# A change to a kernel

A Trainium2 kernel in raw Bass. Each change is traced through the code before it is run; then its result is given, and at the end why.

## The inputs

The reference program's inputs, by name, type and shape:

~~~text
x: float32 [1250, 768]
src: int32 [20000]
dst: int32 [20000]
L0_gnn_W1: float32 [768, 768]
L0_gnn_att_src1: float32 [768]
L0_gnn_att_dst1: float32 [768]
L0_gnn_b1: float32 [768]
L0_gnn_W2: float32 [768, 768]
L0_gnn_att_src2: float32 [768]
L0_gnn_att_dst2: float32 [768]
L0_gnn_b2: float32 [768]
L1_gnn_W1: float32 [768, 2048]
L1_gnn_a1_src: float32 [4, 512]
L1_gnn_a1_dst: float32 [4, 512]
L1_gnn_b1: float32 [2048]
L1_gnn_W2: float32 [2048, 768]
L1_gnn_a2_src: float32 [1, 768]
L1_gnn_a2_dst: float32 [1, 768]
L1_gnn_b2: float32 [768]
~~~

## The kernel

This version passes the check below. Parts that the changes do not touch are left out, as marked.

~~~python
import concourse.bass as bass
from concourse import mybir
from contextlib import ExitStack
N, E, D, HEADS, HID = 1250, 20000, 768, 4, 512
T = 125
NT = N // T
PAIRS = NT // 2
KD = D // 128
KH = HID // 128
HALF = D // 2
CP = 2 * T
CH = 4
# ... lines 13 to 17 left out
AC = 2 * HEADS
HW0, HW1 = D + 2, HID + 2
NATT = 3 + HEADS
LAST = NATT - 1
def gnn(nc, x, src, dst, W1a, s1a, d1a, b1a, W2a, s2a, d2a, b2a, W1b, s1b, d1b, b1b, W2b, s2b, d2b, b2b, out):
# ... lines 23 to 26 left out
    with ctx:
# ... lines 28 to 35 left out
        x1_dram = nc.dram_tensor("x1_dram", (N, D), f32).ap()
        CT = sb("CT", [128, NT * N], u16)
        mask = sb("mask", [128, 2, N], bf16)
        tr_hi = sb("tr_hi", [128, 2, KD, T], f32r)
        tr_lo = sb("tr_lo", [128, 2, KD, T], f32r)
# ... lines 41 to 49 left out
        wb = sb("wb", [128, 2 * KD * (HID + AC) + KH * (D + 2)], f32r)
# ... lines 51 to 55 left out
        wc_raw = sb("wc_raw", [128, KD * (2 + AC)], f32)
        acol = sb("acol", [128, 3, NT, 2 * HEADS], f32)
# ... lines 58 to 72 left out
        WA, WB, WC = KD * (D + 2), KD * (HID + AC), KH * (D + 2)
        w0_hi = wb[:, 0:WA].rearrange("p (k f) -> p k f", f=D + 2)
        w0_lo = wb[:, WA:2 * WA].rearrange("p (k f) -> p k f", f=D + 2)
        w1_hi = wb[:, 0:WB].rearrange("p (k f) -> p k f", f=HID + AC)
        w1_lo = wb[:, WB:2 * WB].rearrange("p (k f) -> p k f", f=HID + AC)
# ... lines 78 to 106 left out
        s_wst, s_att, s_whi, s_wlo, s_wcol, s_wcs, s_hcol = (pair("s_wst"), sem("s_att"), sem("s_whi"), sem("s_wlo"), sem("s_wcol"),
                                                                 sem("s_wcs"), sem("s_hcol"))
        s_nat, s_tr, s_thi, s_tlo, s_tuse = pair("s_nat"), sem("s_tr"), sem("s_thi"), sem("s_tlo"), sem("s_tuse")
# ... lines 110 to 117 left out
        s_sum, s_mean, s_sq, s_var, s_pow, s_fin, s_xst = (sem("s_sum"), sem("s_mean"), sem("s_sq"), sem("s_var"),
                                                           sem("s_pow"), sem("s_fin"), pair("s_xst"))
        FINAL = (1, LAST)
        def head(j): return j - 2 if 2 <= j < LAST else None
        def h_phase(j): return j not in FINAL
        def hw(j): return HID if head(j) is not None else D
        def ky(j): return KH if head(j) is not None else KD
        def tb(j): return 0 if j == 0 else 2 * NT + 2 * NT * head(j)
        def tg(j): return tb(j) + NT
        def ob(j): return {0: 0, 1: 2 * NT, LAST: 3 * NT + 2 * NT * HEADS}[j] if head(j) is None else 3 * NT + 2 * NT * head(j)
        def og(j): return ob(j) + (NT if h_phase(j) else 0)
        def ahead(j): return j > 2 and j != LAST
        def rounds_before(j, i, v): return (PAIRS + 1) * j + (v if isinstance(i, int) and i == 0 else i + 1)
        def hh(j): return j * NT
        def h2b(j): return 0 if j == 0 else (1 + head(j)) * NT
        AS = {j: acol[0:T, min(j, 1) if j < 2 else (1 if j < LAST else 2), :, :] for j in range(NATT)}
        AS[0], AS[1] = acol[0:T, 0, :, 0:2], acol[0:T, 0, :, 2:4]
        AS[LAST] = acol[0:T, 2, :, 0:2]
        def as_of(j): return AS[j][:, :, 0 if head(j) is None else 2 * head(j)]
        def ad_of(j): return AS[j][:, :, 1 if head(j) is None else 2 * head(j) + 1]
        events = []
        def event(key, w, n, k0, c0, width, hi=None, lo=None, att=None, raw=None, ring=True):
            prev = events[-1] if events else None
            e = dict(key=key, w=w, n=n, k0=k0, c0=c0, width=width, hi=hi, lo=lo, att=att, raw=raw, ring=ring, prev=prev,
                     first=sum(e["n"] for e in events),
                     att_first=sum(1 for e in events if e["att"]),
                     col_first=sum(2 * e["n"] for e in events if e["att"]),
                     hi_first=sum(e["n"] for e in events if e["hi"] is not None),
                     own_first=sum(e["n"] for e in events if e["att"] and e["hi"] is not None),
                     slot_first=[sum(e["n"] // 2 if e["ring"] else e["n"] * (1 - q) for e in events) for q in range(2)])
            events.append(e)
        RAW1 = 2 * KD
        def att1(g):
            event("W1b_att%d" % g, W1b, KD, 0, HID * g, HID, att=(s1b, d1b, g), raw=lambda c: RAW1 + AC * c + 2 * g)
        event("W1a", W1a, KD, 0, 0, D, w0_hi, w0_lo, (s1a, d1a, None))
        att1(1)
        event("W2a_att", W2a, KD, 0, 0, D, att=(s2a, d2a, None), raw=lambda c: 2 * c)
# ... lines 155 to 168 stand in the diff
                AT["G", 2 + g] = (None, "W1b%d" % (g + 1), None)
        def weights_at(chunk, phase, j, i, u, points=(0, 1, 2), halves=False):
            at = AT.get((phase, j))
            if isinstance(at, str):
                if 1 in points and (u == 1 or halves) and not (isinstance(i, int) and i == PAIRS - 1):
                    chunk(at, i, None, *((u,) if halves else ()))
            elif at:
                if not isinstance(i, int):
                    if 1 in points:
                        chunk(at[1], i - 1, u)
# ... lines 179 to 187 stand in the diff
            if key == "W1a": return 0
            if key == "W2a": return NT
            if key == "W1b0": return 2 * NT
            g = int(key[3:])
            return 2 * NT + 2 * NT * g if key.startswith("W2b") else 2 * NT + 2 * NT * (g - 1) + NT
        BIAS = [b1a, b2a] + [b1b] * HEADS + [b2b]
        ROUNDS = [(0, 4), (4, 4), (8, 2)]
        NROW = len(ROUNDS)
        def rl_final(j): return 0 if j == 1 else HEADS * PAIRS
        def rl_head(j): return head(j) * PAIRS
        BACK = [stage[0:T, 0, :], stage[0:T, 1, :], attv[0:T, 0, :], attv[0:T, 1, :], nat[0:T, 0, :], nat[0:T, 1, :]]
        def back(t): return ring[0:T, t % 2, :] if t >= NT - 2 else BACK[t % len(BACK)]
        def back_loads(j, t): return (0 if j == 1 else 1 + (t % len(BACK) < NT - 2 - len(BACK))) + t // len(BACK) + 1
        EARLY = 3
        def hst(j): return 0 if j == 0 else (1 + head(j)) * PAIRS
        def pairs(eng, body, after_first=None, before_last=None):
            body(0)
            if after_first:
                after_first()
            with eng.Fori(1, PAIRS - 1, 1) as i:
                body(i)
            if before_last:
                before_last()
            body(PAIRS - 1)
        def rows(i, u): return bass.ds(i * CP + u * T, T)
        def tile_of(i, u): return bass.ds(2 * i + u, 1)
        block = ctx.enter_context(nc.Block())
        @block.sync
        def _(sp):
            sp.dma_start(dst_i, dst.rearrange("(c e) -> c e", e=EC)).then_inc(s_edges, 16)
            sp.dma_start(src_i, src.rearrange("(c e) -> c e", e=EC)).then_inc(s_edges, 16)
            def chunk(key, h, q):
                ev = EV[key]
                w, c = ev["width"], number(ev, h, q)
                if ev["att"] and isinstance(h, int) and c == 0:
                    vectors(ev)
                g = ev["first"] + c
                if not isinstance(h, int) or not ev["ring"] or (ev["prev"] and not ev["prev"]["ring"]):
                    sp.wait_ge(s_wlo, g)
                elif g >= 2:
                    sp.wait_ge(s_wlo, g - 1)
                rows_ = bass.ds(128 * (ev["k0"] + c), 128)
                sp.dma_start(stage[:, q or 0, 0:w], ev["w"][rows_, ev["c0"]:ev["c0"] + w]).then_inc(s_wst[q or 0], 16)
            def vectors(ev):
                va, vd, g = ev["att"]
                if ev["col_first"]:
                    sp.wait_ge(s_wcol, ev["col_first"])
                for n, v in enumerate((va, vd)):
                    row = v.rearrange("(a f) -> a f", a=1) if g is None else v[g:g + 1, :]
                    w = ev["width"]
                    sp.dma_start(attv[:, n, 0:w], row.broadcast_to([128, w])).then_inc(s_att, 16)
            def bias(j):
                if j:
                    sp.wait_ge(s_oev, og(j - 1) + NT)
                else:
                    sp.wait_ge(s_cdone, NT)
                w = hw(j)
                b = BIAS[j][w * head(j):w * (head(j) + 1)] if head(j) is not None else BIAS[j]
                sp.dma_start(brow[:, 0:w], b.rearrange("(a f) -> a f", a=1).broadcast_to([128, w])).then_inc(s_b, 16)
            def mask_load(j, i, u):
                if not (isinstance(i, int) and j == 0 and i == 0):
                    sp.wait_ge(s_mx, NT * j + 2 * i + u - 1)
                sp.dma_start(mask[0:T, u, :], mask_dram[rows(i, u), :]).then_inc(s_ml[u], 16)
            for c in range(KD):
                chunk("W1a", c // 2, c % 2)
            for t in range(NT):
                sp.wait_ge(s_mk, t + 1)
                sp.dma_start(mask_dram[T * t:T * (t + 1), :], mask[0:T, t % 2, :]).then_inc(s_mst[t % 2], 16)
            for u in range(2):
                sp.wait_ge(s_mst[u], 16 * PAIRS)
            sp.wait_ge(s_ctev, 3 * NT)
# ... lines 259 to 265 stand in the diff
                    sp.wait_ge(s_split, NT * (j == LAST) + t - len(BACK) + 1)
                sp.dma_start(back(t), h2_dram[T * t:T * (t + 1), :]).then_inc(s_back[t % len(BACK)], 16)
            def vectors_before_loop(phase, j):
                at = AT.get((phase, j))
                if at and not isinstance(at, str) and at[1] and EV[at[1]]["att"]:
                    vectors(EV[at[1]])
            for j in range(NATT):
                def in_h(i):
                    for u in range(2):
                        if ahead(j):
                            mask_load(j, i, u)
                    for u in range(2):
                        weights_at(chunk, "H", j, i, u)
                def in_g(i):
                    for u in range(2):
                        if not ahead(j) and not (isinstance(i, int) and i == PAIRS - 1):
                            mask_load(j, i + 1, u)
                    for u in range(2):
                        weights_at(chunk, "G", j, i, u)
                if h_phase(j):
                    pairs(sp, in_h, lambda: vectors_before_loop("H", j))
                for u in range(2):
                    if not ahead(j):
                        mask_load(j, 0, u)
                if j in FINAL:
                    for t in range(4):
                        load_back(j, t)
                bias(j)
                if j in FINAL:
                    for t in range(4, NT - 2):
                        load_back(j, t)
                pairs(sp, in_g, lambda: vectors_before_loop("G", j))
            for u in range(2):
                sp.wait_ge(s_hst[u], 16 * (1 + HEADS) * PAIRS)
                sp.wait_ge(s_xst[u], 16 * 2 * PAIRS)
        @block.gpsimd
        def _(pool):
            g = nc.gpsimd
            g.memset(ident[:, :], 0.0).then_inc(s_iota, 1)
            g.memset(edge[0:NT, 20:30], 1.0).then_inc(s_iota, 1)
            g.memset(ones[:, :], 1.0)
            g.memset(expo[:, :], -0.5)
            g.memset(zeros[:, :], 0.0)
            g.iota(iota[:, :], pattern=[[1, N]], base=0, channel_multiplier=0, allow_small_or_imprecise_dtypes=True)
            g.iota(selfcol[:, :], pattern=[[T, NT]], base=0, channel_multiplier=1, allow_small_or_imprecise_dtypes=True)
            g.iota(edge[:, 0:NT], pattern=[[T, NT]], base=0, channel_multiplier=0, allow_small_or_imprecise_dtypes=True)
            g.iota(edge[:, 10:11], pattern=[[1, 1]], base=-NS, channel_multiplier=1, allow_small_or_imprecise_dtypes=True)
            g.iota(edge[:, 11:12], pattern=[[1, 1]], base=1, channel_multiplier=1, allow_small_or_imprecise_dtypes=True)
            pool.wait_ge(s_iota, 2)
            g.affine_select(out=ident[:, :], in_=ident[:, :], compare_op=ALU.not_equal, fill=1.0, base=0,
                            pattern=[[-1, 128]], channel_multiplier=1)
            g.affine_select(out=edge[0:NT, 20:30], in_=edge[0:NT, 20:30], compare_op=ALU.is_gt, fill=0.0, base=0,
                            pattern=[[1, NT]], channel_multiplier=-1).then_inc(s_const, 1)
# ... lines 319 to 325 stand in the diff
                pool.dma_start(ring[0:T, u, :], h2_dram[rows(i, u), :]).then_inc(s_rl[u], 16)
            def h2_store(j, i, u):
                pool.wait_ge(s_h2ev, h2b(j) + 2 * i + u + 1)
                pool.dma_start(h2_dram[rows(i, u), :], ring[0:T, u, :]).then_inc(s_hst[u], 16)
# ... lines 330 to 340 stand in the diff
                            h2_load(j, 0, u)
                    def step(i):
                        for u in range(2):
                            if isinstance(i, int) and i == PAIRS - 1 and ahead(j + 1):
                                load_tile(x1_dram, j + 1, 0, u)
                            h2_store(j, i, u)
                            if more and not (isinstance(i, int) and i == PAIRS - 1):
                                h2_load(j, i + 1, u)
                    pairs(pool, step)
                else:
                    def res_load(i, u):
                        if isinstance(i, int) and i == 0:
                            pool.wait_ge(s_split, f + NT)
                            pool.wait_ge(s_hst[u], 16 * (hst(j - 1) + PAIRS))
                        pool.dma_start(ring[0:T, u, :], (x if j == 1 else x1_dram)[rows(i, u), :]).then_inc(s_rl[u], 16)
                    for u in range(2):
                        res_load(0, u)
                    def finish(i):
                        for u in range(2):
# ... lines 360 to 370 stand in the diff
            def chunk(key, h, q):
                ev = EV[key]
                c = number(ev, h, q)
                if ev["hi"] is None:
                    return
                if isinstance(h, int) and c == 0:
                    free(key)
                act.wait_ge(s_wst[q or 0], 16 * (ev["slot_first"][q or 0] + h + 1))
                o = ev["hi"][:, c, 0:ev["width"]] if isinstance(h, int) else \
                    ev["hi"][:, bass.ds(c, 1), 0:ev["width"]].rearrange("p a f -> p (a f)")
                a(o, stage[:, q or 0, 0:ev["width"]], ACT.Copy).then_inc(s_whi, 1)
            def free(key):
                if w_free(key):
                    act.wait_ge(s_tuse, w_free(key))
                if key == "W2b0":
                    act.wait_ge(s_agg, 2 * NT)
            def free_before_loop(phase, j):
                at = AT.get((phase, j))
                if at and not isinstance(at, str) and at[1] and EV[at[1]]["hi"] is not None:
                    free(at[1])
            def transposed(t, u, K, func, rounds=(0, 1)):
                n = K // 2
                for r in rounds:
                    act.wait_ge(s_tr, 2 * t + r + 1)
                    if r == 0 and not (isinstance(t, int) and t < 2):
                        act.wait_ge(s_tuse, t - 1)
                    a(tr_hi[:, u, n * r:n * (r + 1), :], ps_t[:, 0:n * T].rearrange("p (k n) -> p k n", n=T), func)\
                        .then_inc(s_thi, 1)
            def h_tile(j, i, u):
                t = tb(j) + 2 * i + u
                w = hw(j)
                h = h0_hi if w == D else h1_hi
                act.wait_ge(s_tuse, t + 1)
# ... lines 404 to 423 left out
            def exps(j, i, half):
                exp(j, i, 0, range(PAIRS * half, PAIRS * (half + 1)), 0, CP)
# ... lines 426 to 442 left out
            def evac(j, i, u):
# ... lines 444 to 449 left out
                elif head(j) is not None:
                    act.wait_ge(s_oev, og(j) + 2 * i + u + 1)
                    a(junk[0:T, 0:HID], nat[0:T, u, 0:HID], ACT.Exp).then_inc(s_eexp, 1)
            def aggregate(j):
                if not ahead(j):
                    pair_row(j, 0)
                    first_exps(j, 0)
                    p_high(j, 0, 0)
                    first_exps(j, 1)
                p_high(j, 0, 1)
                func = ACT.Relu if j == 0 else ACT.Copy
                def body(i):
                    peeled = isinstance(i, int)
                    more = not (peeled and i == PAIRS - 1)
                    for u, before in ((0, (i - 1, 1)), (1, (i, 0))):
                        has = not (peeled and i == 0 and u == 0)
                        tt = tg(j) + 2 * before[0] + before[1] if j not in FINAL and has else None
                        if j in FINAL:
                            if u == 0 and more:
                                pair_row(j, i + 1)
                            if has:
                                evac(j, *before)
                            if more:
                                exps(j, i + 1, u)
                            if u == 1 and more:
                                p_high(j, i + 1, 0)
                                p_high(j, i + 1, 1)
                            weights_at(chunk, "G", j, i, u)
                            continue
                        if has:
                            evac(j, *before)
                        if j == 0 and peeled and i == 0:
                            weights_at(chunk, "G", j, i, u)
                        if tt is not None:
                            transposed(tt, before[1], ky(j), func, (0,))
                        if u == 1 and more:
                            exps(j, i + 1, 1)
                        if u == 0 and more:
                            pair_row(j, i + 1)
                        if tt is not None:
# ... lines 490 to 496 stand in the diff
                            p_high(j, i + 1, 1)
                pairs(act, body, lambda: free_before_loop("G", j))
                evac(j, PAIRS - 1, 1)
                if j not in FINAL:
                    transposed(tg(j) + NT - 1, 1, ky(j), func)
            def counts_out(t):
                for r, (t0, n) in enumerate(ROUNDS):
                    rr = 3 * t + r
                    act.wait_ge(s_ctr, rr + 1)
                    a(CT3[0:T, t0:t0 + n, T * t:T * (t + 1)],
                      ps_ct[r][0:T, 0:n * T].rearrange("p (n c) -> p n c", c=T), ACT.Copy).then_inc(s_ctev, 1)
            for c in range(KD):
                chunk("W1a", c // 2, c % 2)
            for t in range(NT):
                if t >= 2:
                    act.wait_ge(s_mk, t - 1)
                act.wait_ge(s_cdone, t + 1)
                a(C[t % 2][0:T, :], ps_c[0:T, 0:N], ACT.Copy).then_inc(s_cev, 1)
                if t:
                    counts_out(t - 1)
            counts_out(NT - 1)
            for j in range(NATT):
                if h_phase(j):
                    for r in range(2):
                        transposed(tb(j), 0, KD, ACT.Copy, (r,))
                        if ahead(j):
                            row(j, r)
                    if ahead(j):
                        row(j, 2)
                    def body(i):
                        for u in range(2):
                            if not (isinstance(i, int) and i == PAIRS - 1 and u == 1):
                                transposed(tb(j) + 2 * i + u + 1, 1 - u, KD, ACT.Copy)
                            weights_at(chunk, "H", j, i, u)
                            if ahead(j) and isinstance(i, int) and i == PAIRS - 1:
# ... lines 532 to 539 left out
                            else:
                                h_tile(j, i, u)
                                if not ahead(j) and isinstance(i, int) and i == PAIRS - 1 and u == 1:
                                    row(j, 0)
                    pairs(act, body)
                    if not ahead(j):
# ... lines 546 to 554 left out
        def _(dve):
            v = nc.vector
            def chunk(key, h, q, half=None):
                ev = EV[key]
                w, c, u = ev["width"], number(ev, h, q), q or 0
                g = ev["first"] + c
                at = (lambda t, a, b: t[:, c, a:b]) if isinstance(h, int) else \
                     (lambda t, a, b: t[:, bass.ds(c, 1), a:b].rearrange("p a f -> p (a f)"))
                if ev["att"] and half != 1:
                    dve.wait_ge(s_att, 32 * (ev["att_first"] + 1))
                    for n in range(2):
                        m = ev["col_first"] + 2 * c + n
                        if n == 0:
                            dve.wait_ge(s_wst[u], 16 * (ev["slot_first"][u] + h + 1))
                            if not (isinstance(g, int) and g == 0):
                                dve.wait_ge(s_wlo, g)
                        if not (isinstance(m, int) and m == 0):
                            dve.wait_ge(s_wcol, m)
                        v.memset(started[:, 2 + n:3 + n], 0.0)
                        v.tensor_tensor_reduce(out=junk[:, 0:w], in0=stage[:, u, 0:w], in1=attv[:, n, 0:w], scale=1.0, scalar=0.0,
                                               op0=ALU.mult, op1=ALU.add, accum_out=wct[:, n:n + 1]).then_inc(s_wcol, 1)
                if half == 0:
                    return
                if ev["hi"] is not None:
                    dve.wait_ge(s_whi, ev["hi_first"] + c + 1)
                    ins = v.tensor_tensor(at(ev["lo"], 0, w), stage[:, u, 0:w], at(ev["hi"], 0, w).bitcast(f32), ALU.subtract)
                if ev["att"]:
                    dve.wait_ge(s_wcol, ev["col_first"] + 2 * c + 2)
                    if ev["hi"] is None:
                        to = ev["raw"](c)
                        ins = v.tensor_copy(wc_raw[:, bass.ds(to, 2)], wct[:, :])
                    else:
                        v.tensor_copy(at(ev["hi"], w, w + 2), wct[:, :]).then_inc(s_wcs, 1)
                        dve.wait_ge(s_wcs, ev["own_first"] + c + 1)
                        ins = v.tensor_tensor(at(ev["lo"], w, w + 2), wct[:, :], at(ev["hi"], w, w + 2).bitcast(f32), ALU.subtract)
                ins.then_inc(s_wlo, 1)
            def columns(hi, lo, w, raw, n, last, count):
                dve.wait_ge(s_wlo, done(last))
                r = wc_raw[:, raw:raw + KD * n].rearrange("p (k c) -> p k c", c=n)
                v.tensor_copy(hi[:, :, w:w + n], r).then_inc(s_hcol, 1)
                dve.wait_ge(s_hcol, count + 1)
                v.tensor_tensor(lo[:, :, w:w + n], r, hi[:, :, w:w + n].bitcast(f32), ALU.subtract).then_inc(s_hcol, 1)
# ... lines 597 to 619 left out
            def a_cols(j, where, i, u):
                if where == "H":
                    to, c, p = AS[j], (2 if j == 0 else AC), ps_o[0:T, 2 * u + 1, hw(j) // 2:hw(j) // 2 + (2 if j == 0 else AC)]
# ... lines 623 to 625 left out
                if where == "G" and head(j):
# ... lines 627 to 643 left out
            def maxes(j, i, u):
                n = NT * j + 2 * i + u
                if isinstance(i, int) and i == 0 and u == 0:
                    dve.wait_ge(s_rev, NROW * (j + 1))
                dve.wait_ge(s_ml[u], 16 * (PAIRS * j + i + 1))
                v.memset(started[0:T, u:u + 1], 0.0)
                v.tensor_tensor_reduce(out=mask[0:T, u, :], in0=arow[0:T, :], in1=mask[0:T, u, :],
                                       scale=1.0, scalar=NEG, op0=ALU.add, op1=ALU.max,
                                       accum_out=mtile[0:T, u:u + 1]).then_inc(s_mx, 1)
                if ahead(j):
                    dve.wait_ge(s_mx, n + 1)
                    v.tensor_copy(M[0:T, tile_of(i, u)], mtile[0:T, u:u + 1]).then_inc(s_mcol, 1)
            def pair_cols(j, i):
                n = 4 * (PAIRS * j + i)
                two = bass.ds(2 * i, 2)
                if ahead(j):
# ... lines 660 to 698 left out
            def args(j, i, half): arg(j, i, 0, range(PAIRS * half, PAIRS * (half + 1)), 0, CP)
            def counts(j, i, half): count(j, i, 0, range(PAIRS * half, PAIRS * (half + 1)), 0, CP)
# ... lines 701 to 707 left out
            def norm(j, i, u):
# ... lines 709 to 720 left out
                if j in FINAL and not (isinstance(i, int) and i == 0 and j == 1):
                    if not (isinstance(i, int) and i == 0):
                        dve.wait_ge(s_xst[u], 16 * (PAIRS * (j == LAST) + i))
# ... lines 724 to 741 left out
            def stage2(j, i, u):
# ... lines 743 to 746 left out
                elif head(j) is not None:
                    e = NT * (j - 2) + 2 * i + u
                    dve.wait_ge(s_eexp, e + 1)
                    v.tensor_scalar(junk[0:T, 0:HID], junk[0:T, 0:HID], 1.0, -1.0, ALU.min, ALU.add).then_inc(s_emin, 1)
                    dve.wait_ge(s_emin, e + 1)
                    v.scalar_tensor_tensor(out=nat[0:T, u, 0:HID], in0=nat[0:T, u, 0:HID], scalar=0.0, in1=junk[0:T, 0:HID],
# ... lines 753 to 756 left out
            def stage4(j, i, u):
# ... lines 758 to 761 left out
                        .then_inc(s_fin, 1)
                    return
                t = tg(j) + 2 * i + u
                dve.wait_ge(s_tuse, t + 1)
                a_cols(j, "G", i, u)
                if head(j):
                    dve.wait_ge(s_rl[u], 16 * (rl_head(j) + i + 1))
                    r3 = ring[0:T, u, :].rearrange("p (b f) -> p b f", b=2)
                    v.tensor_tensor(r3, r3, ps_h2[0:T, :, 0:HALF], ALU.add).then_inc(s_h2ev, 1)
                else:
                    if not (isinstance(i, int) and i == 0 and j == 0):
                        dve.wait_ge(s_hst[u], 16 * (hst(j) + i))
                    v.tensor_copy(ring[0:T, u, :].rearrange("p (b f) -> p b f", b=2), ps_h2[0:T, :, 0:HALF])\
                        .then_inc(s_h2ev, 1)
            def aggregate(j):
                if not ahead(j):
                    scaled(j)
                    maxes(j, 0, 0)
                    maxes(j, 0, 1)
                    pair_cols(j, 0)
                    pair_diag(j, 0)
                    split_low(j, range(EARLY, 5))
                    first_args(j, 0)
                    first_counts(j, 0)
                    if j in FINAL:
                        split_low(j, range(5, 6))
                        p_low(j, 0, 0)
                        split_low(j, range(6, NT))
                        first_args(j, 1)
                    else:
                        first_args(j, 1)
                        p_low(j, 0, 0)
                first_counts(j, 1)
                p_low(j, 0, 1)
# ... lines 796 to 801 stand in the diff
                            if u == 0 and more:
                                maxes(j, i + 1, 0)
                                maxes(j, i + 1, 1)
                                pair_cols(j, i + 1)
                                pair_diag(j, i + 1)
                            if has:
                                stage1(j, *before)
                            if not (peeled and i == 0):
                                stage4(j, *before2)
                            if more:
                                args(j, i + 1, u)
                            if has:
                                stage2(j, *before)
                            if more:
                                counts(j, i + 1, u)
                            if u == 1 and more:
                                p_low(j, i + 1, 0)
                                p_low(j, i + 1, 1)
                            weights_at(chunk, "G", j, i, u)
                            continue
                        if has:
                            stage1(j, *before)
                        if not (peeled and i == 0):
                            stage4(j, *before2)
                        if u == 0 and more and not ahead(j):
                            maxes(j, i + 1, 0)
# ... lines 828 to 861 stand in the diff
                stage2(j, PAIRS - 1, 1)
                stage3(j, PAIRS - 1, 1, (0, 1) if j == 0 else (0,))
                if j not in FINAL:
                    stage4(j, PAIRS - 1, 0)
                if j:
                    stage3(j, PAIRS - 1, 1, (1,))
                split_low(j + 1, range(EARLY))
                stage4(j, PAIRS - 1, 1)
            dve.sem_inc(s_oh, CH * NS)
            dve.wait_ge(s_edges, 32)
            v.tensor_copy(dst_f, dst_i)
            v.tensor_copy(src_f, src_i).then_inc(s_conv, 1)
            dve.wait_ge(s_conv, 1)
            v.tensor_reduce(out=edge[0:NS, 12:13], in_=dst_f, axis=AX.X, op=ALU.min)
            v.tensor_reduce(out=edge[0:NS, 13:14], in_=dst_f, axis=AX.X, op=ALU.max).then_inc(s_prep, 1)
            dve.wait_ge(s_prep, 1)
            dve.wait_ge(s_const, 1)
            ed = lambda a, b, p=NS: edge[0:p, a:b]
            v.tensor_scalar(ed(30, 40), ed(0, NT), ed(13, 14), None, ALU.is_le)
            v.tensor_scalar(ed(40, 50), ed(0, NT), float(T - 1), ed(12, 13), ALU.add, ALU.is_ge).then_inc(s_prep, 1)
            dve.wait_ge(s_prep, 2)
            v.tensor_tensor(ed(30, 40), ed(30, 40), ed(40, 50), ALU.mult).then_inc(s_prep, 1)
            dve.wait_ge(s_prep, 3)
            v.tensor_scalar(ed(40, 50), ed(30, 40), ed(10, 11), None, ALU.mult)
            v.tensor_scalar(ed(50, 60), ed(30, 40), ed(11, 12), None, ALU.mult).then_inc(s_prep, 1)
            dve.wait_ge(s_etr, 1)
            v.tensor_copy(ecol[0:T], ps_t[0:T, 0:2 * CH * NS].rearrange("p (q c) -> p q c", q=2 * CH)).then_inc(s_ecol, 1)
            dve.wait_ge(s_ltr, 1)
            ps_lim = ps_a
            v.tensor_reduce(out=ed(14, 15, NT), in_=ps_lim[0:NT, 0:NS], axis=AX.X, op=ALU.min)
            v.tensor_reduce(out=ed(15, 16, NT), in_=ps_lim[0:NT, NS:2 * NS], axis=AX.X, op=ALU.max).then_inc(s_prep, 1)
            dve.wait_ge(s_prep, 5)
            v.tensor_scalar(ed(14, 15, NT), ed(14, 15, NT), float(NS), float(NS - 1), ALU.add, ALU.min).then_inc(s_prep, 1)
# ... lines 895 to 906 left out
            for c in range(KD):
                chunk("W1a", c // 2, c % 2)
# ... lines 909 to 934 left out
            for j in range(NATT):
                if h_phase(j):
                    if j == 2:
                        dve.wait_ge(s_agg, 2 * NT)
                        v.memset(h1_hi[0:T, :, HID:HID + 2].bitcast(f32), 1.0)
                        v.memset(h1_lo[0:T, :, HID:HID + 2].bitcast(f32), 0.0).then_inc(s_ones, 1)
                    for r in range(2):
                        if ahead(j):
                            diag(j, r)
                        low(tb(j), 0, KD, False, (r,))
                    if ahead(j):
                        diag(j, 2)
                        scaled(j)
                    def body(i):
                        for u in range(2):
                            nxt = () if isinstance(i, int) and i == PAIRS - 1 and u == 1 else (0, 1)
                            low(tb(j) + 2 * i + u + 1, 1 - u, KD, False, nxt[0:1])
                            last = isinstance(i, int) and i == PAIRS - 1
                            if ahead(j) and not last:
                                maxes(j, i, u)
                            if ahead(j) and last and u == 0:
                                pair_cols(j, 0)
                                pair_diag(j, 0)
                            weights_at(chunk, "H", j, i, u, (0,))
                            low(tb(j) + 2 * i + u + 1, 1 - u, KD, False, nxt[1:2])
                            weights_at(chunk, "H", j, i, u, (1,), True)
                            if ahead(j):
                                if last and u == 0:
                                    first_args(j, 0)
                                if last and u == 1:
                                    first_counts(j, 0)
                                h_low(j, i, u)
                                if last and u == 1:
                                    p_low(j, 0, 0)
                                    first_args(j, 1)
                            else:
                                dve.wait_ge(s_hhi, hh(j) + 2 * i + u + 1)
                                a_cols(j, "H", i, u)
                                h_low(j, i, u)
                            weights_at(chunk, "H", j, i, u, (2,))
                            if not ahead(j) and last:
                                diag(j, u)
                    pairs(dve, body)
                    if not ahead(j):
                        dve.wait_ge(s_oev, ob(j) + NT)
                        diag(j, 2)
                else:
# ... lines 982 to 984 left out
                    if j == LAST:
                        dve.wait_ge(s_tuse, 2 * NT + 2 * NT * HEADS)
# ... lines 987 to 990 left out
        def _(pe):
            mm = nc.tensor.matmul
            def transposes(t, u, K, ready, r):
# ... lines 994 to 1003 left out
                ins.then_inc(s_tr, 1)
# ... lines 1005 to 1048 left out
            def y_ready(j, i, u):
                def f():
                    if head(j) is None:
                        pe.wait_ge(s_oev, og(j) + 2 * i + u + 1)
                    else:
                        pe.wait_ge(s_y, NT * head(j) + 2 * i + u + 1)
                return f
            def next_h(j, i, u, between={}):
                t = tg(j) + 2 * i + u
                pe.wait_ge(s_tlo, 2 * t + 2)
                if isinstance(i, int) and i == 0 and u == 0:
                    pe.wait_ge(s_wlo, done("W2a" if j == 0 else "W2b%d" % head(j)))
# ... lines 1061 to 1115 left out
            for j in range(NATT):
                if h_phase(j):
                    hi, lo = (w0_hi, w0_lo) if j == 0 else (w1_hi, w1_lo)
                    w = hw(j) // 2
                    parts = ((0, w), (w, 2 * w + {0: 2, 2: AC}.get(j, 0)))
                    n_nat = 0 if j == 0 else PAIRS * (1 + head(j))
                    def nat_ready(i, u):
                        return lambda: pe.wait_ge(s_nat[u], 16 * (n_nat + i + 1))
                    def h_tile(i, u):
                        t, o = tb(j) + 2 * i + u, ob(j) + 2 * i + u
                        first = isinstance(i, int) and i == 0
                        pe.wait_ge(s_tlo, 2 * t + 2)
                        if first and u == 0:
                            pe.wait_ge(s_wlo, done({0: "W1a"}.get(j, "W1b%d" % (head(j) or 0))))
# ... lines 1130 to 1133 left out
                        if not (j == 0 and first):
                            pe.wait_ge(s_oev, o - 1)
                        between = {}
                        if not (isinstance(i, int) and i == PAIRS - 1 and u == 1):
                            nxt = (i, 1) if u == 0 else (i + 1, 0)
                            between = {0: lambda: transposes(t + 1, 1 - u, KD, nat_ready(*nxt), 0),
                                       3: lambda: transposes(t + 1, 1 - u, KD, None, 1)}
                        if ahead(j) and isinstance(i, int) and i == PAIRS - 1 and u == 0:
                            between[4] = lambda: pair_row(j, 0)
                        if not ahead(j) and isinstance(i, int) and i == PAIRS - 1 and u == 1:
                            between[4] = lambda: row(j, 0)
                        product(ps_o[0:T, 2 * u:2 * u + 2], KD, u, hi, lo, parts, between)
                    for r in range(2):
                        transposes(tb(j), 0, KD, nat_ready(0, 0), r)
                        if ahead(j):
                            row(j, r)
                    if ahead(j):
# ... lines 1151 to 1154 left out
                    if ahead(j):
# ... lines 1156 to 1167 left out
                def body(i):
                    peeled = isinstance(i, int)
                    more = not (peeled and i == PAIRS - 1)
                    for u, b in ((0, (i - 1, 1)), (1, (i, 0))):
                        has = j not in FINAL and not (peeled and i == 0 and u == 0)
# ... lines 1173 to 1177 left out
                        if peeled and i == 0:
                            if u == 1:
                                between[4 if j in FINAL else 2] = lambda: pair_row(j, 1)
                        elif u == 0 and more:
                            between[5 if j in FINAL else 6] = lambda: pair_row(j, i + 1)
                        sum_tile(j, i, u, between)
                        if has and not (peeled and i == PAIRS - 1 and u == 1):
# ... lines 1185 to 1194 left out
def kernel(**inputs):
# ... lines 1196 to 1200 left out
    arrays, args = {}, []
    for name in _INS:
        a = np.ascontiguousarray(inputs[name])
        arrays["in_" + name] = a
        args.append(nc.dram_tensor("in_" + name, a.shape, mb.dt.from_np(a.dtype), kind="ExternalInput").ap())
    args.append(nc.dram_tensor("out_0", (N, D), mb.dt.float32, kind="ExternalOutput").ap())
    gnn(nc, *args)
    r = run(nc, [arrays], core_ids=[0])
    return r.results[0]["out_0"]
~~~

## The check

Each version is built for the chip and then run in the instruction-level simulator with its race detector on. The run must end, and the outputs must be finite and agree with the reference within bounds. A version can fail by a data race, a semaphore race, a deadlock, NaN or inf, wrong values, a read of memory that it has not written, or a refusal by the build. The simulator fills memory that was never written with NaN and refuses most reads of bytes that still belong to an earlier tile.

## Change 1, to the kernel above

~~~diff
--- before.py
+++ after.py
@@ -155,14 +155,14 @@
         event("W2a", W2a, KD, 0, 0, D, w0_hi, w0_lo)
         att1(2)
         att1(3)
+        att1(0)
         for g in range(HEADS):
             event("W1b%d" % g, W1b, KD, 0, HID * g, HID, w1_hi, w1_lo)
-            if g == 0:
-                att1(0)
             event("W2b%d" % g, W2b, KH, KH * g, 0, D, w2_hi, w2_lo, (s2b, d2b, 0), ring=False)
         EV = {e["key"]: e for e in events}
         def done(key): return EV[key]["first"] + EV[key]["n"]
-        AT = {("H", 0): ("W1b_att1", "W2a_att", None), ("G", 0): ("W2a", "W1b_att2", "W1b_att3"), ("G", 1): (None, "W1b0", "W1b_att0")}
+        AT = {("H", 0): ("W1b_att1", "W2a_att", None), ("G", 0): ("W2a", "W1b_att2", ("W1b_att3", "W1b_att0")),
+              ("G", 1): (None, "W1b0", None)}
         for g in range(HEADS):
             AT["H", 2 + g] = "W2b%d" % g
             if g + 1 < HEADS:
@@ -179,9 +179,10 @@
                 elif i == 0 and at[0]:
                     for c in [3 * u + point for point in points]:
                         chunk(at[0], c // 2, c % 2)
-                elif i and at[2] and u == 0:
-                    for c in [2 * point + q for point in points for q in range(2)]:
-                        chunk(at[2], c // 2, c % 2)
+                elif i and at[2]:
+                    n = 2 + u
+                    for c in [n * point + q for point in points for q in range(n) if n * point < KD]:
+                        chunk(at[2][u], c // 2, c % 2)
         def number(ev, h, q):
             return 2 * h + q if ev["ring"] else h
         def w_free(key):
@@ -259,7 +260,7 @@
             def load_back(j, t):
                 sp.wait_ge(s_hst[t % 2], 16 * (hst(j - 1) + t // 2 + 1))
                 if t == 0:
-                    sp.wait_ge(s_wlo, done("W1b_att3" if j == 1 else "W2b%d" % (HEADS - 1)))
+                    sp.wait_ge(s_wlo, done("W1b_att0" if j == 1 else "W2b%d" % (HEADS - 1)))
                 if t == 4:
                     sp.wait_ge(s_tr, 2 * (tg(j - 1) + NT))
                 if t >= len(BACK):
@@ -319,7 +320,8 @@
             def load_tile(srcd, j, i, u):
                 t = tb(j) + 2 * i + u
                 if not (j == 0 and isinstance(i, int) and i == 0):
-                    pool.wait_ge(s_tr, 2 * (t - 1))
+                    if not (j == 2 and isinstance(i, int) and i == 0):
+                        pool.wait_ge(s_tr, 2 * (t - 1))
                 pool.dma_start(nat[0:T, u, :], srcd[rows(i, u), :]).then_inc(s_nat[u], 16)
             def h2_load(j, i, u):
                 pool.wait_ge(s_hst[u], 16 * (hst(j) + i))
@@ -330,11 +332,8 @@
             for j in range(NATT):
                 f = NT * (j == LAST)
                 if h_phase(j):
-                    if j == 2:
-                        for u in range(2):
-                            pool.wait_ge(s_xst[u], 16 * PAIRS)
                     pairs(pool, lambda i: [load_tile(x if j == 0 else x1_dram, j, i, u) for u in range(2)
-                                           if not (ahead(j) and isinstance(i, int) and i == 0)])
+                                           if not (head(j) is not None and isinstance(i, int) and i == 0)])
                     more = head(j) is not None and head(j) > 0
                     if more:
                         for u in range(2):
@@ -360,11 +359,19 @@
                             n = f + 2 * i + u
                             pool.wait_ge(s_var, n + 1)
                             g.tensor_tensor(rstd[0:T, u:u + 1], col[0:T, u, 5:6], expo[0:T, :], ALU.pow).then_inc(s_pow, 1)
-                            if not (isinstance(i, int) and i == PAIRS - 1):
+                            last = isinstance(i, int) and i == PAIRS - 1
+                            if not last:
                                 res_load(i + 1, u)
+                            elif j == 1 and u == 1:
+                                next_block(0)
                             pool.wait_ge(s_fin, n + 1)
                             pool.dma_start((x1_dram if j == 1 else out)[rows(i, u), :], nat[0:T, u, :]).then_inc(s_xst[u], 16)
+                    def next_block(u):
+                        pool.wait_ge(s_xst[u], 16 * PAIRS)
+                        load_tile(x1_dram, 2, 0, u)
                     pairs(pool, finish)
+                    if j == 1:
+                        next_block(1)
         @block.scalar
         def _(act):
             a = nc.scalar.activation
@@ -490,7 +497,7 @@
                             transposed(tt, before[1], ky(j), func, (1,))
                         if not (j == 0 and peeled and i == 0):
                             weights_at(chunk, "G", j, i, u)
-                        if u == 0 and more:
+                        if u == 0 and more and not (peeled and i == 0):
                             exps(j, i + 1, 0)
                         if u == 1 and more:
                             p_high(j, i + 1, 0)
@@ -796,6 +803,7 @@
                 def body(i):
                     peeled = isinstance(i, int)
                     more = not (peeled and i == PAIRS - 1)
+                    first = peeled and i == 0
                     for u, before, before2 in ((0, (i - 1, 1), (i - 1, 0)), (1, (i, 0), (i - 1, 1))):
                         has = not (peeled and i == 0 and u == 0)
                         if j in FINAL:
@@ -828,34 +836,37 @@
                         if has:
                             stage2(j, *before)
                         if u == 1 and more:
+                            if first:
+                                args(j, i + 1, 0)
                             args(j, i + 1, 1)
                         if u == 0 and more:
                             if not ahead(j):
                                 maxes(j, i + 1, 1)
                             pair_cols(j, i + 1)
                             pair_diag(j, i + 1)
-                            if peeled and ahead(j):
-                                maxes(j, PAIRS - 1, 0)
                         weights_at(chunk, "G", j, i, u, (0,))
                         if has:
                             stage3(j, *before, (0,))
                         if u == 1 and more:
+                            if first:
+                                counts(j, i + 1, 0)
                             counts(j, i + 1, 1)
                         if has:
                             stage3(j, *before, (1,))
                         weights_at(chunk, "G", j, i, u, (1,))
-                        if u == 0 and more:
+                        if u == 0 and more and not first:
                             args(j, i + 1, 0)
                             counts(j, i + 1, 0)
                         if u == 1 and more:
                             p_low(j, i + 1, 0)
                             p_low(j, i + 1, 1)
-                            if peeled and ahead(j):
+                            if first and ahead(j):
+                                maxes(j, PAIRS - 1, 0)
                                 maxes(j, PAIRS - 1, 1)
                         weights_at(chunk, "G", j, i, u, (2,))
                 pairs(dve, body, lambda: columns(w0_hi, w0_lo, D, 0, 2, "W2a", 0) if j == 0 else None)
                 if j == 1:
-                    columns(w1_hi, w1_lo, HID, RAW1, AC, "W1b_att0", 2)
+                    columns(w1_hi, w1_lo, HID, RAW1, AC, "W1b0", 2)
                 stage1(j, PAIRS - 1, 1)
                 if j in FINAL:
                     stage4(j, PAIRS - 1, 0)
~~~

### Trace

1. Hunks in order, without judgement.
- Events: `att1(0)` moves ahead of `W1b0`. `AT["G",0][2]` becomes a pair of keys and `AT["G",1][2]` becomes None.
- `weights_at`: the last-trip branch takes `at[2][u]`, with n = 2 + u chunks per point.
- `load_back`: its t == 0 wait on `s_wlo` now names `W1b_att0`. This guards `stage` and `attv`.
- `load_tile`: for j == 2, i == 0 the `s_tr` wait is dropped. This touches `nat`.
- Pool H phase: the `s_xst` waits for j == 2 are removed, and i == 0 loads are skipped for every head.
- `finish`/`next_block`: tile 0 of block 2 is loaded at the end of j == 1 (`nat`, `s_nat`, `s_xst`).
- Scalar `aggregate`: `exps(j, i + 1, 0)` is no longer issued at peeled i == 0.
- Vector `aggregate`: for the first trip, `args` and `counts` of half 0 move from u == 0 to u == 1, and `maxes(j, PAIRS - 1, 0)` moves to u == 1. `columns` for j == 1 names `W1b0`.

2. Event numbers. KD = 6, so `first` runs W1a 0, att1 6, W2a_att 12, W2a 18, att2 24, att3 30, att0 36, W1b0 42, W2b0 48. The call order is H0: att1, W2a_att; G0: W2a, att2, att3, att0; G1: W1b0. This matches the event order. For att0, `col_first` is 60 and `att_first` is 5, so the vector loads wait for `s_wcol` 60 and the reduce waits for `s_att` 192. W1b0's `hi_first` counts only events with `hi`, and att0 has none, so it stays 12. The numbering is consistent.

3. Do the last-trip chunks cover c = 0..5 once? With u = 0, n = 2: 0,1 / 2,3 / 4,5. With u = 1, n = 3: 0,1,2 / 3,4,5, and point 2 fails `n * point < KD` because 6 < 6 is false. Only `("G", 0)` has a non-None third entry, and it is a pair, so `at[2][u]` indexes correctly. The scalar engine returns early on `if ev["hi"] is None`.

4. Can the back loads overwrite `stage` or `attv` too soon? `done("W1b_att0")` is 42, and att0's last chunk on the vector engine raises `s_wlo` to 42 after its reduces have read both buffers. W2b0's `vectors` now waits for `s_wcol` 72, which is reached already in G0, while `attv` holds back tiles in G1. However, the sync queue first executes all of G1's `mask_load` calls, which wait for `s_mx` values raised by `maxes(1, 1, ..)` and later, and those follow `split_low(j, range(6, NT))` on the vector queue. The printed order covers the reuse.

5. `columns(..., "W1b0", 2)`: `done("W1b0")` is 48, and att0's copies into `wc_raw` were counted by 42. The read finds all four heads' columns written.

6. Removed waits on the pool queue. The dropped items are `s_xst[u]` 80 for both u and `s_tr` 38/40. `next_block(0)` runs at i = 4, u = 1 and waits for `s_xst[0]` at `16 * PAIRS` = 80; that needs all five u = 0 stores, the fifth issued one step earlier. The DMA semaphore is met only at the full total, so `nat[0]` has been read and x1 rows 0..124 have landed. `next_block(1)` does the same for slot 1 after the loop, so the block-2 loads that follow are behind both. The `s_tr` value 40 was already required by `load_back` at t == 4 before `nat` was overwritten in G1. `next_block` is bound before `pairs(pool, finish)` runs.

7. Is the tile loaded twice or never? H2 now skips i = 0, and `next_block` loads it for u = 0 and 1. Heads 3 to 5 get theirs from `step`, under `ahead(j + 1)`. `nat_ready(0, u)` for j == 2 asks for 16 * (5 + 0 + 1) = 96: five loads in block 0 plus one. The count agrees.

8. Scalar hunk, run by hand for j = 0 at body(0), non-FINAL, with `more` true.
- u = 0: `pair_row(0, 1)` is issued; the new condition `u == 0 and more and not (peeled and i == 0)` is false, so `exps(0, 1, 0)` is not issued.
- u = 1: `exps(j, i + 1, 1)` issues `exps(0, 1, 1)` only, then `p_high(0, 1, 0)` and `p_high(0, 1, 1)` follow.
Is half 0 issued anywhere else? `exps(j, i, half)` covers `range(PAIRS * half, PAIRS * (half + 1))`, so half 1 covers blocks 5 to 9 only. In body(1) the calls are `exps(j, 2, ..)`. `first_exps` is for pair 0. The FINAL branch `exps(j, i + 1, u)` is skipped for j = 0. Line offsets settle that no line was added nearby: the hunk goes from 490 to 497, the same +7 as the one before it ends with, and the next from 796 to 803. So the exponentials of blocks 0 to 4 of pair 1 are never issued by the scalar engine, in every non-FINAL phase.

9. Vector side of the same trip. At u = 1 the new code issues `args(0, 1, 0)`, `args(0, 1, 1)`, then `counts(0, 1, 0)` and `counts(0, 1, 1)`, then `p_low(0, 1, 0)` and `p_low(0, 1, 1)`. The move pairs with an expected half-0 exponential at u = 1 on the scalar queue, which is absent. Middle trips keep both halves on both engines: args 0 and 1 against exps 0 and 1. Only the first trip is unbalanced, five blocks short.

10. What does the imbalance do? The bodies of `arg`, `exp` and `count` are left out, so the exact semaphore and step are not printed. The stages cross engines: vector args, scalar exponentials, vector counts, scalar `p_high`. Engines synchronise only through semaphores, as the Trainium skill's architecture overview states, so counts must wait for exponentials. With cumulative waits, as every visible wait here is, the scalar engine's total is short by half a pair. `counts(0, 1, 0)` may pass on half 1's increments or stall. By `counts(0, 1, 1)` the required total exceeds what has been issued.

11. Can the scalar queue make up the deficit? After `exps(0, 1, 1)` it reaches `p_high` for pair 1, whose input is the counted weights of that pair. Past that it needs `exps(0, 2, 0)`, whose `args(0, 2, 0)` stand behind `counts(0, 1, 1)` on the vector queue. The Trainium skill's PSUM text says the scalar and vector queues are strict FIFO, so neither can reach past the blocked instruction. Vector waits for scalar and scalar waits for vector.

12. Remaining vector moves. `maxes(j, 4, 0)` now runs just before `maxes(j, 4, 1)`; `s_mx` order is the same, and its column of `M` is needed only for pair 4. The first-trip `args` still follow `pair_diag(j, 1)`, issued at u = 0. Nothing else stands out.

13. Weighing. The weight reordering and the early `nat` load close on printed waits. The dropped `exps(j, 1, 0)` is certain on every schedule and is met in the first aggregation. Because the wait lines are unseen, wrong or stale weights are a lesser possibility, but a shortfall in a cumulative producer-consumer count points to a hang in the first trip of G0.

Verdict before the run: it deadlocks (chance of passing: 4 in 100).

### Result

The version deadlocked.

~~~text
DeadlockException: Deadlock detected!
simulate(): machine quiescent with 17 timeline(s) still parked — deadlock:
  core 0 I-10715: parked on SemWait { wait: SyncWait { sync_type: semaphore, id: 133, ant_name: Some("s_tlo"), wait_mode: sem_ge_imm, wait_value: Some(22), wait_reg: None }, receive_overhead_ns: 12 }
  core 0 I-16021: parked on SemWait { wait: SyncWait { sync_type: semaphore, id: 125, ant_name: Some("s_wlo"), wait_mode: sem_ge_reg, wait_value: None, wait_reg: Some("SP_tmp_194") }, receive_overhead_ns: 0 }
  core 0 I-1648: parked on SemWait { wait: SyncWait { sync_type: semaphore, id: 152, ant_name: Some("s_p"), wait_mode: sem_ge_imm, wait_value: Some(30), wait_reg: None }, receive_overhead_ns: 4 }
  core 0 I-5162: parked on SemWait { wait: SyncWait { sync_type: semaphore, id: 151, ant_name: Some("s_exp"), wait_mode: sem_ge_imm, wait_value: Some(26), wait_reg: None }, receive_overhead_ns: 7 }
[cut]
~~~

## Trying a fix

Step 8 found it: the first trip never issues `exps(0, 1, 0)`. Likely pair 0 raises `s_exp` to 20 and half 1 to 25, so 26 parks `counts(0, 1, 1)`, and `s_p` 30 likely parks `p_high`. The message is cut. The lost call belongs at u == 1.

~~~diff
--- before.py
+++ after.py
@@ -491,4 +491,6 @@
                             transposed(tt, before[1], ky(j), func, (0,))
                         if u == 1 and more:
+                            if peeled and i == 0:
+                                exps(j, i + 1, 0)
                             exps(j, i + 1, 1)
                         if u == 0 and more:
~~~

The scalar queue now issues both halves in the order of the vector queue's `args` and `counts`, so each block again gets one exponential. Both `args` calls precede `counts`, and `W2a` chunk 5 needs only vector chunk 3, which also precedes `counts`, so no cycle shows. Risks remain in later phases that the hang hid: the early `nat` load, the moved `maxes` and the reordered weights. Their printed waits agree, so a pass is likely. Chance of passing: 86 in 100.

The patched version passed the check.

The pass confirms that the lost first-half call caused the hang, and that no second fault lay behind it in this check; the patched version was not run on a chip. The patch cures the fault and gives up no hunk of the change. No run tested the early `nat` load, the `maxes` or the weights alone. The messages print the waits for `s_exp` 26 and `s_p` 30; the totals 20 and 25, and the calls that the two waits belong to, marked likely, rest on left-out lines and stay unproven.

## Why change 1 failed

The deciding rule comes from the code: a semaphore wait needs increments that are issued, and the later `exps` depend on `args` behind the blocked instruction. Before the change the call under `if u == 0 and more:`, which also ran in the first trip, protected this. A chip would likely hang as well: the Trainium skill's page on hangs lists an unsatisfiable set of semaphore waits as a cause.

The trace in hindsight. Steps 8 and 9 decided it, and the pass of the patched version bears them out.

Step 1 is false at "tile 0 of block 2": `next_block(0)` and `next_block(1)` load pair 0 of phase 2, which is tiles 0 and 1.

Step 4 is false at "raised by `maxes(1, 1, ..)` and later": the `mask_load(1, 0, u)` waits are 9 and 10, met by the last `maxes` of block 0, and the `mask_load(1, 1, u)` waits are 11 and 12, met by `maxes(1, 0, 0)` and `maxes(1, 0, 1)`. Its later waits, up to 18 from `maxes(1, 3, 1)`, still follow `split_low(j, range(6, NT))`.

Step 7 is false at "Heads 3 to 5": these are phases j = 3 to 5, heads 1 to 3.

Steps 10 and 11 rested on left-out bodies of `count` and `p_high`; step 12's use of `M` rested on other left-out lines. The runs settle that the shortfall hangs and, through `s_tlo` 22, place it in the first trip of G0. Which of the two `counts` stalls stays open.

To carry over. When a peeled first trip is rescheduled across engines, list each half's `args`, `exps` and `counts` calls per queue for that trip; a call that a guard removes must be issued again at a point that the wait counting it does not hold back, unless that wait is dropped or lowered too.
